# A change to a kernel

A Trainium2 kernel in Tile for eight cores. Each change is traced through the code before it is run; then its result is given, and at the end why.

## The inputs

From the reference program:

~~~python
kernel_name = 'mk_adaln_ffn_d2_seqx_r8_ce3ab3'
~~~

The reference program's inputs, by name, type and shape, before any split over the cores:

~~~text
x: bfloat16 [4, 256, 256]
fside_BxSx1_0: bfloat16 [4, 256, 1]
cond_2048: bfloat16 [4, 256]
L0_ffn_w_gate: bfloat16 [1024, 256]
L0_ffn_w_up: bfloat16 [1024, 256]
L0_ffn_w_down: bfloat16 [256, 1024]
L1_cond_W_ih: bfloat16 [256, 768]
L1_cond_W_hh: bfloat16 [256, 768]
L1_cond_b_ih: bfloat16 [768]
L1_cond_b_hh: bfloat16 [768]
L1_ffn_w_gate: bfloat16 [1024, 256]
L1_ffn_w_up: bfloat16 [1024, 256]
L1_ffn_w_down: bfloat16 [256, 1024]
L1_ffn_ln_weight: bfloat16 [1024]
~~~

## The kernel

This version passes the check below. Lines that stand in the diff are not repeated here, as marked.

~~~python
import numpy as np
import ml_dtypes
import concourse.bass as bass
import concourse.tile as tile
from concourse import mybir
from concourse.dve_ops import TENSOR_MUL_SAT
F32 = mybir.dt.float32
BF = mybir.dt.bfloat16
I32 = mybir.dt.int32
I16 = mybir.dt.int16
ENG = (mybir.EngineType.DVE, mybir.EngineType.Activation, mybir.EngineType.PE, mybir.EngineType.Pool, mybir.EngineType.SP)
A = mybir.AluOpType
ACT = mybir.ActivationFunctionType
AX = mybir.AxisListType
RG = [list(range(8))]
ROWS8 = ("core_a", "core_b", "hbm")
TOPK = 2560
NIT = 7
WIN = 0.007
BIG = 3.0e38
MAGIC23 = 1.5 * 2.0**23
def input_shard_spec():
    b = ("core_a", "core_b")
    return {
        "x": (b, None, None),
        "fside_BxSx1_0": (b, None, None),
        "cond_2048": (b, None),
        "L0_ffn_w_gate": (ROWS8, None),
        "L0_ffn_w_up": (ROWS8, None),
        "L0_ffn_w_down": (None, ROWS8),
        "L1_ffn_w_gate": (ROWS8, None),
        "L1_ffn_w_up": (ROWS8, None),
        "L1_ffn_w_down": (None, ROWS8),
    }
def kernel(tc, ins, outs):
    nc = tc.nc
    V, S, G, T = nc.vector, nc.scalar, nc.gpsimd, nc.tensor
    out = outs[0]
    eye = np.eye(128)
    one = np.ones((128, 128))
    tab_d = nc.inline_tensor(np.concatenate([eye, 1 - eye, one, one, 1 - eye], 1).astype(ml_dtypes.bfloat16), name="mask_tab")
    frac_d = nc.inline_tensor((np.arange(1, 33) / 33.0).astype(np.float32).reshape(1, 32), name="frac_tab")
# ... lines 43 to 48 stand in the diff
        nc.sync.dma_start(out=xb[:], in_=ins["x"][0, :, :].rearrange("(a p) d -> p a d", a=2))
        w0 = sb.tile([128, 768], BF, name="w0")
        nc.scalar.dma_start(out=w0[:, 0:256], in_=ins["L0_ffn_w_gate"][:, :])
        junk = sb.tile([128, 512], F32, name="junk")
        S.activation(junk[:, 0:8], ones_b[:, 0:8], ACT.Exp)
        condb = sb.tile([128, 256], BF, name="condb")
        nc.sync.dma_start(out=condb[:], in_=ins["cond_2048"][0:1, :].broadcast_to([128, 256]))
        nc.sync.dma_start(out=w0[:, 256:512], in_=ins["L0_ffn_w_up"][:, :])
        tab = sb.tile([128, 640], BF, name="tab")
        nc.sync.dma_start(out=tab[:], in_=tab_d[:, :])
        ident = tab[:, 0:128]
        fsb = sb.tile([128, 2], BF, name="fsb")
        nc.sync.dma_start(out=fsb[:], in_=ins["fside_BxSx1_0"][0, :, 0].rearrange("(a p) -> p a", a=2))
        nc.sync.dma_start(out=w0[:, 512:768].rearrange("p (c i) -> p c i", c=2), in_=ins["L0_ffn_w_down"][:, :].rearrange("(c p) i -> p c i", c=2))
        frac = sb.tile([128, 32], F32, name="frac")
        nc.sync.dma_start(out=frac[:], in_=frac_d[0:1, :].broadcast_to([128, 32]))
        w1 = sb.tile([128, 768], BF, name="w1")
        nc.sync.dma_start(out=w1[:, 0:256], in_=ins["L1_ffn_w_gate"][:, :])
        nc.sync.dma_start(out=w1[:, 256:512], in_=ins["L1_ffn_w_up"][:, :])
        nc.sync.dma_start(out=w1[:, 512:768].rearrange("p (c i) -> p c i", c=2), in_=ins["L1_ffn_w_down"][:, :].rearrange("(c p) i -> p c i", c=2))
        condT = sb.tile([128, 2], BF, name="condT")
        nc.sync.dma_start(out=condT[:], in_=ins["cond_2048"][0, :].rearrange("(c p) -> p c", c=2))
        wih = sb.tile([128, 2, 768], BF, name="wih")
        nc.sync.dma_start(out=wih[:], in_=ins["L1_cond_W_ih"][:, :].rearrange("(c p) g -> p c g", c=2))
        whh = sb.tile([128, 2, 768], BF, name="whh")
        nc.sync.dma_start(out=whh[:], in_=ins["L1_cond_W_hh"][:, :].rearrange("(c p) g -> p c g", c=2))
        bia = sb.tile([2, 768], BF, name="bia")
        nc.sync.dma_start(out=bia[0:1, :], in_=ins["L1_cond_b_ih"][:].rearrange("(o g) -> o g", o=1))
        nc.sync.dma_start(out=bia[1:2, :], in_=ins["L1_cond_b_hh"][:].rearrange("(o g) -> o g", o=1))
        bhn = sb.tile([1, 256], BF, name="bhn")
        nc.sync.dma_start(out=bhn[:], in_=ins["L1_cond_b_hh"][512:768].rearrange("(o g) -> o g", o=1))
        lnw = sb.tile([128, 1024], BF, name="lnw")
        nc.sync.dma_start(out=lnw[:], in_=ins["L1_ffn_ln_weight"][:].rearrange("(o g) -> o g", o=1).broadcast_to([128, 1024]))
        pidv = nc.vector.partition_id()
        hv = pidv % 2
        idxv = hv * pidv
        pidg = nc.gpsimd.partition_id()
# ... lines 86 to 93 stand in the diff
        V.memset(mh[:], -0.5)
        every0 = sb.tile([128, 8, 512], BF, name="every0")
        every0d = sb.tile([128, 8, 256], BF, name="every0d")
# ... lines 97 to 106 stand in the diff
            def bcast(dst, src):
                sem = cc.sems[nsem[0]]
                nsem[0] += 1
                inc = cc.remote_dma_broadcast_einops(dst, src, remote_sem=sem, repeat="R p f -> S p R f")
                cc.wait_inc(sem, inc, acquire=[dst])
            nmx = sb.tile([128, 2], F32, name="nmx")
            fs = sb.tile([128, 2], F32, name="fs")
            ex = sb.tile([128, 2, 256], F32, name="ex")
            ssum = sb.tile([128, 2], F32, name="ssum")
# ... lines 116 to 122 stand in the diff
            am = sb.tile([128, 24], BF, name="am")
            ew = sb.tile([128, 24], BF, name="ew")
            iw = sb.tile([128, 24], BF, name="iw")
            bw = sb.tile([128, 24], BF, name="bw")
            yw = sb.tile([128, 768], BF, name="yw")
            mw = sb.tile([128, 768], BF, name="mw")
            tw = sb.tile([128, 768], BF, name="tw")
            qw = sb.tile([128, 768], BF, name="qw")
            GU, DN = (0, 16), (16, 24)
            def blk(t, r):
                return t[:, 32 * r[0]:32 * r[1]].rearrange("p (b e) -> p b e", e=32)
            def flat(t, r):
                return t[:, 32 * r[0]:32 * r[1]]
            def sca(t, r):
                return t[:, r[0]:r[1]].unsqueeze(2).broadcast_to([128, r[1] - r[0], 32])
            def wq_max(r):
# ... lines 139 to 145 stand in the diff
            def wq_mul(r):
                V.custom_op(TENSOR_MUL_SAT, out=blk(yw, r), in0=blk(w0, r), in1=sca(iw, r), s0=6.0, s1=-6.0)
            def wq_exp(r):
                V.tensor_scalar(flat(mw, r).bitcast(I16), flat(yw, r).bitcast(I16), 0x7F80, None, A.bitwise_and)
                V.tensor_scalar(flat(mw, r), flat(mw, r), 1.0, 96.0, A.max, A.mult)
            def wq_add(r):
                V.tensor_tensor(flat(tw, r), flat(yw, r), flat(mw, r), A.add)
            def wq_sub(r):
                V.tensor_tensor(flat(tw, r), flat(tw, r), flat(mw, r), A.subtract)
            def wq_fin(r):
                V.tensor_tensor(blk(qw, r), blk(tw, r), sca(bw, r), A.mult)
            def wtrans(q, dst, tagp, n0, n1):
                n = n1 - n0
                p = psum(tagp, [128, 128 * n], BF)
                for i in range(n):
# ... lines 161 to 190 stand in the diff
            V.tensor_scalar(t1[:, 0:1], pc[:, 0:1], slope, 1.0 + (16384.0 - TOPK) * slope, A.mult, A.add)
            V.tensor_scalar(t1[:, 1:2], t1[:, 0:1], t0[:, 0:1], 1.0 + WIN, A.mult, A.mult)
# ... lines 193 to 201 stand in the diff
            cand = sb.tile([128, 8], F32, name="cand")
# ... lines 203 to 232 stand in the diff
                p32 = psum("pD", [128, 32])
                for i in range(8):
                    T.matmul(p32[:], ones_b[:], cmpt[:, i, :], start=(i == 0), stop=(i == 7))
                for f in fill[r]:
                    f()
# ... lines 238 to 286 stand in the diff
            iv = [sb.tile([128, 16], F32, name=f"iv{n}") for n in range(2)]
            eb = [sb.tile([128, 16], F32, name=f"eb{n}") for n in range(2)]
            yq = [sb.tile([128, 512], F32, name=f"yq{n}") for n in range(2)]
            mq = [sb.tile([128, 512], BF, name=f"mq{n}") for n in range(2)]
            qq = [sb.tile([128, 512], BF, name=f"qq{n}") for n in range(2)]
            iq = [sb.tile([128, 512], BF, name=f"iq{n}") for n in range(2)]
            def b3(t, lo=0, hi=16):
                return t[:, 32 * lo:32 * hi].rearrange("p (b e) -> p b e", e=32)
            def bb(t, lo=0, hi=16):
                return t[:, lo:hi].unsqueeze(2).broadcast_to([128, hi - lo, 32])
            def f_inter(n):
                V.tensor_tensor(inter[n][:], sg[:, 512 * n:512 * n + 512], pus[n][:], A.mult)
            def f_max(n):
                V.tensor_reduce(ab[n][:], b3(inter[n]), AX.X, A.max, apply_absolute_value=True)
            def f_scale(n):
                V.tensor_scalar(ab[n][:], ab[n][:], 2.0**-100, None, A.max)
                V.tensor_scalar(iv[n][:].bitcast(I32), ab[n][:].bitcast(I32), 0x7F800000, 0x7F800000, A.bitwise_and, A.bitwise_xor)
                V.tensor_scalar(eb[n][:].bitcast(I32), ab[n][:].bitcast(I32), 0x7F800000, None, A.bitwise_and)
            def f_mul(n):
                V.custom_op(TENSOR_MUL_SAT, out=b3(yq[n]), in0=b3(inter[n]), in1=bb(iv[n]), s0=3.75, s1=-3.75)
            def f_exp(n):
                hi16 = yq[n][:].bitcast(I16).rearrange("p (f t) -> p f t", t=2)[:, :, 1]
                V.tensor_scalar(mq[n][:].bitcast(I16), hi16, 0x7F80, None, A.bitwise_and)
                V.tensor_scalar(mq[n][:], mq[n][:], 0.5, 1.5 * 2.0**20, A.max, A.mult)
            def f_round(E, n, lo, hi):
                c = slice(32 * lo, 32 * hi)
# ... lines 313 to 342 stand in the diff
            r_ = sb.tile([128, 2, 128], BF, name="r_")
            z_ = sb.tile([128, 2, 128], F32, name="z_")
            o_ = sb.tile([128, 2, 128], BF, name="o_")
            u_ = sb.tile([128, 2, 128], BF, name="u_")
# ... lines 347 to 388 stand in the diff
            for it in range(NIT):
                prev, cur = hs[(it + 1) % 2], hs[it % 2]
                pr, pz, pn = nxt
                bs = bnds[it]
                if it > 0:
                    for pp, c, g, k in (
                        (pr, 0, 0, 0), (pr, 1, 0, 0), (pn, 0, 4, 0), (pn, 1, 4, 0), (pz, 0, 2, 0), (pz, 1, 2, 0),
                        (pr, 0, 0, 1), (pr, 1, 0, 1), (pn, 0, 4, 1), (pn, 1, 4, 1), (pz, 0, 2, 1), (pz, 1, 2, 1),
                    ):
                        hmm(pp, c, g, k, prev)
# ... lines 399 to 462 stand in the diff
                pt = psum("pA", [128, 2, 128], BF)
                for c in range(2):
                    T.transpose(pt[:, c, :], hfin[:, c, 1:129], ident)
                return pt
            ph = rowmajor()
            phf = ph[:].rearrange("p a b -> p (a b)")
            ha = sb.tile([128, 4], F32, name="ha")
            V.tensor_reduce(ha[:, 0:1], phf, AX.X, A.max, apply_absolute_value=True)
            V.tensor_scalar(ha[:, 0:1], ha[:, 0:1], 1e-5, None, A.max)
            V.reciprocal(ha[:, 1:2], ha[:, 0:1])
            V.tensor_scalar(ha[:, 1:2], ha[:, 1:2], 127.0, None, A.mult)
            sgu = sb.tile([128, 3], F32, name="sgu")
            V.tensor_scalar(sgu[:], wsc[:], ha[:, 0:1], 1.0 / 127.0, A.mult, A.mult)
            qr = sb.tile([128, 256], F32, name="qr")
# ... lines 477 to 482 stand in the diff
            qT = sb.tile([128, 2, 128], BF, name="qT")
            V.tensor_copy(qT[:], pq[:])
            hh = sb.tile([128, 1024], F32, name="hh")
            hw = sb.tile([128, 1024], F32, name="hw")
            ss = sb.tile([128, 2], F32, name="ss")
            hm = sb.tile([128, 2], F32, name="hm")
            for n in range(2):
                pg = psum("pE" if n == 0 else "pF", [128, 512])
                pu = psum("pG" if n == 0 else "pH", [128, 512])
                for k in range(2):
                    T.matmul(pg[:], qT[:, k, :], every1[:, 4 * n:4 * n + 4, 128 * k:128 * k + 128], start=(k == 0), stop=(k == 1))
                for k in range(2):
                    T.matmul(pu[:], qT[:, k, :], every1[:, 4 * n:4 * n + 4, 256 + 128 * k:384 + 128 * k], start=(k == 0), stop=(k == 1))
                sl = slice(512 * n, 512 * n + 512)
                S.activation(sg[:, sl], pg[:], ACT.Silu, scale=sgu[:, 0:1])
                V.scalar_tensor_tensor(hh[:, sl], pu[:], sgu[:, 1:2], sg[:, sl], A.mult, A.mult)
# ... lines 499 to 533 stand in the diff
~~~

## The check

Each version is built for the chip and then run in the instruction-level simulator with its race detector on. The run must end, and the outputs must be finite and agree with the reference within bounds. A version can fail by a data race, a semaphore race, a deadlock, NaN or inf, wrong values, a read of memory that it has not written, or a refusal by the build. The simulator fills memory that was never written with NaN and refuses most reads of bytes that still belong to an earlier tile. Tile gives a tile its slot at its first write; tiles of one tag take their slots in the order in which the code first writes them, while other ready work may be reordered; a deadlock over slots is found when the kernel is built.

## Change 1, to the kernel above

~~~diff
--- before.py
+++ after.py
@@ -43,6 +43,10 @@
     with tc.sbuf_pool(name="sb", bufs=1) as sb, tc.psum_pool(name="ps", bufs=1) as ps, tc.manual_schedule(engines=set(ENG)):
         def psum(tag, shape, dt=F32):
             return ps.tile(shape, dt, name=tag, tag=tag)
+        def warm(tag, n, w=512):
+            p = psum(tag, [128, 512])
+            for _ in range(n):
+                T.matmul(p[:, 0:w], tab[:, 0:128], tab[:, 128:128 + w], start=True, stop=True)
         ones_b = sb.tile([128, 128], BF, name="ones_b")
         V.memset(ones_b[:], 1.0)
         xb = sb.tile([128, 2, 256], BF, name="xb")
@@ -86,8 +90,10 @@
         idxg = (pidg % 2) * pidg
         ones_f = sb.tile([128, 128], F32, name="ones_f")
         V.memset(ones_f[:], 1.0)
-        half_f = sb.tile([128, 128], F32, name="half_f")
-        V.memset(half_f[:], 0.5)
+        half_b = sb.tile([128, 128], BF, name="half_b")
+        V.memset(half_b[:], 0.5)
+        magic = sb.tile([128, 1], F32, name="magic")
+        V.memset(magic[:], MAGIC23)
         ones_r = sb.tile([2, 128], BF, name="ones_r")
         V.memset(ones_r[:], 1.0)
         mh = sb.tile([128, 1], F32, name="mh")
@@ -97,10 +103,10 @@
         every1 = sb.tile([128, 8, 768], BF, name="every1")
         allst = sb.tile([128, 8, 3], F32, name="allst")
         bnds = [sb.tile([128, 9, 2], BF, name=f"bnd{k}") for k in range(NIT)]
-        outall = [sb.tile([128, 8, 128], BF, name=f"outall{i}") for i in range(2)]
+        outall = sb.tile([128, 8, 256], BF, name="outall")
         with tc.collective(
             replica_groups=RG,
-            shared_outs=[every0[:], every0d[:], every1[:], allst[:], outall[0][:], outall[1][:]] + [b[:] for b in bnds[1:]],
+            shared_outs=[every0[:], every0d[:], every1[:], allst[:], outall[:]] + [b[:] for b in bnds[1:]],
             sems=6 + NIT,
         ) as cc:
             nsem = [0]
@@ -116,7 +122,7 @@
             rs = sb.tile([128, 2], F32, name="rs")
             rf = sb.tile([128, 2], F32, name="rf")
             adj = sb.tile([128, 2, 256], F32, name="adj")
-            pos = sb.tile([128, 2], F32, name="pos")
+            pos = sb.tile([128, 2], BF, name="pos")
             for i in range(2):
                 V.tensor_reduce(nmx[:, i:i + 1], xb[:, i, :], AX.X, A.max, negate=True)
                 S.activation(ex[:, i, :], xb[:, i, :], ACT.Exp, bias=nmx[:, i:i + 1], accum_out=ssum[:, i:i + 1])
@@ -139,7 +145,6 @@
                 V.tensor_reduce(am[:, r[0]:r[1]], blk(w0, r), AX.X, A.max, apply_absolute_value=True)
             def wq_scale(r):
                 e = ew[:, r[0]:r[1]]
-                V.tensor_scalar(e.bitcast(I16), am[:, r[0]:r[1]].bitcast(I16), 0x7F80, None, A.bitwise_and)
                 V.tensor_scalar(e, e, 2.0**-100, None, A.max)
                 V.tensor_scalar(iw[:, r[0]:r[1]].bitcast(I16), e.bitcast(I16), -1.0, float(256 << 7), A.mult, A.add)
                 V.tensor_scalar(bw[:, r[0]:r[1]], e, 0.25, None, A.mult)
@@ -161,30 +166,31 @@
                     T.transpose(p[:, 128 * i:128 * i + 128], q[:, 128 * (n0 + i):128 * (n0 + i) + 128], ident)
                 S.activation(dst[:], p[:], ACT.Copy)
             wq_max(GU)
+            V.tensor_scalar(fs[:], fsb[:], 1.0 / 16.0, None, A.mult)
+            V.reciprocal(rs[:], ssum[:])
             condm = sb.tile([128, 2, 256], BF, name="condm")
             V.tensor_tensor(condm[:], condb[:].unsqueeze(1).broadcast_to([128, 2, 256]), tab[:, 128:640].rearrange("p (a d) -> p a d", a=2), A.mult)
-            V.tensor_scalar(fs[:], fsb[:], 1.0 / 16.0, None, A.mult)
-            V.reciprocal(rs[:], ssum[:])
-            wq_scale(GU)
             V.tensor_tensor(rf[:], rs[:], fs[:], A.mult)
+            V.tensor_scalar(ew[:, 0:16].bitcast(I16), am[:, 0:16].bitcast(I16), 0x7F80, None, A.bitwise_and)
             for i in range(2):
                 V.scalar_tensor_tensor(adj[:, i, :], ex[:, i, :], rf[:, i:i + 1], condm[:, i, :], A.mult, A.mult)
                 S.activation(junk[:, 256 * i:256 * i + 256], adj[:, i, :], ACT.Relu, accum_out=pos[:, i:i + 1])
+            wq_scale(GU)
             adjf = adj[:].rearrange("p a b -> p (a b)")
             wq_mul(GU)
             pm = psum("pB", [128, 8])
             for i in range(2):
-                T.matmul(pm[:, 0:1], ones_f[:], pos[:, i:i + 1], start=(i == 0), stop=(i == 1))
+                T.matmul(pm[:, 0:1], ones_b[:], pos[:, i:i + 1], start=(i == 0), stop=(i == 1))
             t0 = sb.tile([128, 2], F32, name="t0")
             V.tensor_scalar(t0[:, 0:1], pm[:, 0:1], 5.90 / 65536.0, None, A.mult)
             V.tensor_scalar(t0[:, 1:2], pm[:, 0:1], -5.90 / 65536.0, None, A.mult)
-            cnt = sb.tile([128, 2], F32, name="cnt")
+            cnt = sb.tile([128, 2], BF, name="cnt")
             cj = sb.tile([128, 512], BF, name="cj")
             V.tensor_scalar(cj[:, 0:256], adj[:, 0, :], t0[:, 0:1], 0.0, A.is_ge, A.add, accum_out=cnt[:, 0:1])
             S.activation(junk[:, 0:256], adj[:, 1, :], ACT.Sign, bias=t0[:, 1:2], accum_out=cnt[:, 1:2])
             pc = psum("pD", [128, 8])
-            T.matmul(pc[:, 0:1], ones_f[:], cnt[:, 0:1], start=True, stop=False)
-            T.matmul(pc[:, 0:1], half_f[:], cnt[:, 1:2], start=False, stop=True)
+            T.matmul(pc[:, 0:1], ones_b[:], cnt[:, 0:1], start=True, stop=False)
+            T.matmul(pc[:, 0:1], half_b[:], cnt[:, 1:2], start=False, stop=True)
             wq_exp(GU)
             slope = 1.0 / (1.32 * TOPK)
             t1 = sb.tile([128, 4], F32, name="t1")
@@ -193,9 +199,20 @@
             V.tensor_scalar(t1[:, 2:3], t1[:, 0:1], t0[:, 1:2], 1.0 + WIN, A.mult, A.mult)
             V.tensor_scalar(t1[:, 3:4], t1[:, 0:1], t0[:, 0:1], 1.0 - WIN, A.mult, A.mult)
             hi, nhi, lo = t1[:, 1:2], t1[:, 2:3], t1[:, 3:4]
-            hc = sb.tile([128, 1], F32, name="hc")
-            S.activation(junk[:], adjf, ACT.Sign, bias=nhi, accum_out=hc[:])
+            hc = sb.tile([128, 2], BF, name="hc")
+            for i in range(2):
+                S.activation(junk[:, 0:256], adj[:, i, :], ACT.Sign, bias=nhi, accum_out=hc[:, i:i + 1])
             S.activation(junk[:, 0:8], ones_b[:, 0:8], ACT.Silu)
+            wst = sb.tile([128, 1], F32, name="wst")
+            offs = sb.tile([128, 3, 32], F32, name="offs")
+            pw = sb.tile([128, 3], F32, name="pw")
+            nw = sb.tile([128, 3], F32, name="nw")
+            G.tensor_tensor(wst[:], hi, lo, A.subtract)
+            for r in range(3):
+                G.tensor_scalar(offs[:, r, :], frac[:], wst[:], 33.0 ** -r, A.mult, A.mult)
+            for r in range(3):
+                G.tensor_scalar(nw[:, r:r + 1], wst[:], -(33.0 ** -(r + 1)), None, A.mult)
+                G.tensor_scalar(pw[:, r:r + 1], wst[:], 33.0 ** -(r + 1), None, A.mult)
             mskd = sb.tile([128, 512], F32, name="mskd")
             V.scalar_tensor_tensor(mskd[:], adjf, hi, adjf, A.is_lt, A.mult)
             wq_add(GU)
@@ -203,30 +220,21 @@
             V.max(cand[:], mskd[:])
             wq_sub(GU)
             ph_ = psum("pB", [128, 8])
-            T.matmul(ph_[:, 0:1], half_f[:], hc[:], start=True, stop=True)
-            wst = sb.tile([128, 4], F32, name="wst")
-            V.tensor_tensor(wst[:, 3:4], hi, lo, A.subtract)
-            wq_fin(GU)
+            for i in range(2):
+                T.matmul(ph_[:, 0:1], half_b[:], hc[:, i:i + 1], start=(i == 0), stop=(i == 1))
             mine0 = sb.tile([128, 512], BF, name="mine0")
-            wtrans(qw, mine0, "pA", 0, 4)
             kk = sb.tile([128, 1], F32, name="kk")
-            V.tensor_scalar(kk[:], ph_[:, 0:1], -1.0, TOPK - 32768.0, A.mult, A.add)
             cnd = [sb.tile([128, 8], F32, name=f"cnd{r}") for r in range(3)]
             V.tensor_scalar(cnd[0][:], cand[:], lo, None, A.subtract)
-            offs = sb.tile([128, 3, 32], F32, name="offs")
-            nw = sb.tile([128, 3], F32, name="nw")
-            for r in range(3):
-                V.tensor_scalar(offs[:, r, :], frac[:], wst[:, 3:4], 33.0 ** -r, A.mult, A.mult)
-            for r in range(3):
-                V.tensor_scalar(nw[:, r:r + 1], wst[:, 3:4], -(33.0 ** -(r + 1)), None, A.mult)
+            V.tensor_scalar(kk[:], ph_[:, 0:1], -1.0, TOPK - 32768.0, A.mult, A.add)
             cmpt = sb.tile([128, 8, 32], BF, name="cmpt")
             jj = sb.tile([128, 3], F32, name="jj")
             j32 = sb.tile([128, 32], F32, name="j32")
             lox = sb.tile([128, 3], F32, name="lox")
             fill = [
+                [lambda: wq_fin(GU), lambda: wtrans(qw, mine0, "pA", 0, 4)],
                 [lambda: wq_max(DN)],
-                [lambda: wq_scale(DN), lambda: wq_mul(DN)],
-                [lambda: wq_exp(DN)],
+                [lambda: V.tensor_scalar(ew[:, 16:24].bitcast(I16), am[:, 16:24].bitcast(I16), 0x7F80, None, A.bitwise_and), lambda: wq_scale(DN)],
             ]
             for r in range(3):
                 V.tensor_tensor(cmpt[:], cnd[r][:].unsqueeze(2).broadcast_to([128, 8, 32]), offs[:, r, :].unsqueeze(1).broadcast_to([128, 8, 32]), A.is_ge)
@@ -238,49 +246,65 @@
                 V.tensor_scalar(j32[:], p32[:], kk[:], 0.0, A.is_ge, A.add, accum_out=jj[:, r:r + 1])
                 if r < 2:
                     V.scalar_tensor_tensor(cnd[r + 1][:], jj[:, r:r + 1].broadcast_to([128, 8]), nw[:, r:r + 1], cnd[r][:], A.mult, A.add)
-                    V.scalar_tensor_tensor(lox[:, r:r + 1], jj[:, r:r + 1], nw[:, r:r + 1], lo if r == 0 else lox[:, 0:1], A.mult, A.subtract)
-                    if r == 0:
-                        V.tensor_scalar(lox[:, 0:1], lox[:, 0:1], -1.0, None, A.mult)
-                else:
-                    V.scalar_tensor_tensor(lox[:, 2:3], jj[:, 2:3], nw[:, 2:3], lox[:, 1:2], A.mult, A.add)
-            thr = sb.tile([128, 1], F32, name="thr")
-            V.tensor_scalar(thr[:], lox[:, 2:3], -1.0, None, A.mult)
+                V.scalar_tensor_tensor(lox[:, r:r + 1], jj[:, r:r + 1], pw[:, r:r + 1], lo if r == 0 else lox[:, r - 1:r], A.mult, A.add)
+            thr = lox[:, 2:3]
             bcast(every0[:], mine0[:])
+            st = sb.tile([128, 3], F32, name="st")
+            for i in range(3):
+                S.activation(junk[:, 0:256], w1[:, 256 * i:256 * i + 256], ACT.Abs, accum_out=st[:, i:i + 1])
+            bcast(allst[:], st[:])
             mask = sb.tile([128, 256], BF, name="mask")
-            V.tensor_scalar(mask[:], adj[:, bass.ds(hv, 1), :].rearrange("p o d -> p (o d)"), thr[:], None, A.is_ge)
+            V.tensor_scalar(mask[:], adj[:, bass.ds(hv, 1), :].rearrange("p o d -> p (o d)"), thr, None, A.is_ge)
             pmt = psum("pB", [128, 2, 128], BF)
             for k in range(2):
                 T.transpose(pmt[:, k, :], mask[:, 128 * k:128 * k + 128], ident)
             maskT = sb.tile([128, 2, 128], BF, name="maskT")
+            wq_mul(DN)
+            V.tensor_copy(maskT[:], pmt[:])
+            wq_exp(DN)
             wq_add(DN)
-            V.tensor_copy(maskT[:], pmt[:])
             wq_sub(DN)
             wq_fin(DN)
+            stt = sb.tile([128, 3], F32, name="stt")
+            V.tensor_reduce(stt[:], allst[:].rearrange("p r f -> p f r"), AX.X, A.add)
             pgs = [psum("pE", [128, 512]), psum("pF", [128, 512])]
             pus = [psum("pG", [128, 512]), psum("pH", [128, 512])]
+            mine0d = sb.tile([128, 256], BF, name="mine0d")
+            sg = sb.tile([128, 1024], F32, name="sg")
+            xo = sb.tile([128, 256], BF, name="xo")
+            G.tensor_copy(xo[:], xb[:, bass.ds(pidg % 2, 1), :].rearrange("p o d -> p (o d)"))
+            pxt = psum("pD", [128, 2, 128], BF)
             for n in range(2):
                 for k in range(2):
                     T.matmul(pgs[n][:], maskT[:, k, :], every0[:, 4 * n:4 * n + 4, 128 * k:128 * k + 128], start=(k == 0), stop=(k == 1))
                 for k in range(2):
                     T.matmul(pus[n][:], maskT[:, k, :], every0[:, 4 * n:4 * n + 4, 256 + 128 * k:384 + 128 * k], start=(k == 0), stop=(k == 1))
-            mine0d = sb.tile([128, 256], BF, name="mine0d")
-            sg = sb.tile([128, 1024], F32, name="sg")
-            S.activation(sg[:, 0:512], pgs[0][:], ACT.Silu)
+                S.activation(sg[:, 512 * n:512 * n + 512], pgs[n][:], ACT.Silu)
             wtrans(qw, mine0d, "pC", 4, 6)
-            S.activation(sg[:, 512:1024], pgs[1][:], ACT.Silu)
-            S.activation(junk[:, 0:8], ones_b[:, 0:8], ACT.Sigmoid)
             bcast(every0d[:], mine0d[:])
-            xo = sb.tile([128, 256], BF, name="xo")
-            G.tensor_copy(xo[:], xb[:, bass.ds(pidg % 2, 1), :].rearrange("p o d -> p (o d)"))
-            pxt = psum("pD", [128, 2, 128], BF)
+            pst = psum("pB", [128, 8])
+            T.matmul(pst[:, 0:3], ones_f[:], stt[:], start=True, stop=True)
             for k in range(2):
                 T.transpose(pxt[:, k, :], xo[:, 128 * k:128 * k + 128], ident)
             xT = sb.tile([128, 2, 128], F32, name="xT")
             S.activation(xT[:], pxt[:], ACT.Copy)
-            st = sb.tile([128, 3], F32, name="st")
-            for i in range(3):
-                S.activation(junk[:, 0:256], w1[:, 256 * i:256 * i + 256], ACT.Abs, accum_out=st[:, i:i + 1])
-            bcast(allst[:], st[:])
+            S.activation(junk[:, 0:8], ones_b[:, 0:8], ACT.Sigmoid)
+            wsc = sb.tile([128, 3], F32, name="wsc")
+            thp = sb.tile([128, 3], F32, name="thp")
+            thn = sb.tile([128, 3], F32, name="thn")
+            tern = sb.tile([128, 768], BF, name="tern")
+            tpos = sb.tile([128, 768], BF, name="tpos")
+            tneg = sb.tile([128, 768], BF, name="tneg")
+            mine1 = sb.tile([128, 768], BF, name="mine1")
+            def l1_scales():
+                V.tensor_scalar(wsc[:], pst[:, 0:3], 1.0 / 262144.0, 1e-5, A.mult, A.max)
+                V.tensor_scalar(thp[:], wsc[:], 0.5, None, A.mult)
+                V.tensor_scalar(thn[:], wsc[:], -0.5, None, A.mult)
+            def l1_tern(i):
+                sl = slice(256 * i, 256 * i + 256)
+                G.tensor_scalar(tpos[:, sl], w1[:, sl], thp[:, i:i + 1], None, A.is_gt)
+                G.tensor_scalar(tneg[:, sl], w1[:, sl], thn[:, i:i + 1], None, A.is_lt)
+                G.tensor_tensor(tern[:, sl], tpos[:, sl], tneg[:, sl], A.subtract)
             iqT = sb.tile([128, 8, 128], BF, name="iqT")
             inter = [sb.tile([128, 512], F32, name=f"inter{n}") for n in range(2)]
             ab = [sb.tile([128, 16], F32, name=f"ab{n}") for n in range(2)]
@@ -313,30 +337,11 @@
                 E.tensor_tensor(yq[n][:, c], yq[n][:, c], mq[n][:, c], A.add)
                 E.tensor_tensor(qq[n][:, c], yq[n][:, c], mq[n][:, c], A.subtract)
                 E.tensor_tensor(b3(iq[n], lo, hi), b3(qq[n], lo, hi), bb(eb[n], lo, hi), A.mult)
-            ptq = [psum("pA", [128, 4, 128], BF), psum("pC", [128, 4, 128], BF)]
+            ptq = psum("pA", [128, 8, 128], BF)
             def f_trans(n, h):
                 for j in range(2 * h, 2 * h + 2):
-                    T.transpose(ptq[n][:, j, :], iq[n][:, 128 * j:128 * j + 128], ident)
-                S.activation(iqT[:, 4 * n + 2 * h:4 * n + 2 * h + 2, :], ptq[n][:, 2 * h:2 * h + 2, :], ACT.Copy)
-            f_inter(0)
-            f_max(0)
-            f_inter(1)
-            f_scale(0)
-            f_max(1)
-            f_mul(0)
-            f_exp(0)
-            f_round(G, 0, 9, 16)
-            f_scale(1)
-            f_mul(1)
-            f_exp(1)
-            f_round(G, 1, 14, 16)
-            f_round(V, 0, 0, 9)
-            f_round(V, 1, 0, 7)
-            f_round(V, 1, 7, 14)
-            f_trans(0, 0)
-            f_trans(1, 0)
-            f_trans(0, 1)
-            f_trans(1, 1)
+                    T.transpose(ptq[:, 4 * n + j, :], iq[n][:, 128 * j:128 * j + 128], ident)
+                S.activation(iqT[:, 4 * n + 2 * h:4 * n + 2 * h + 2, :], ptq[:, 4 * n + 2 * h:4 * n + 2 * h + 2, :], ACT.Copy)
             inn = sb.tile([128, 2, 128], BF, name="inn")
             gib = sb.tile([128, 4, 128], BF, name="gib")
             hs = [sb.tile([128, 2, 129], BF, name=f"hs{i}") for i in range(2)]
@@ -347,42 +352,59 @@
             v_ = sb.tile([128, 2, 128], BF, name="v_")
             n_ = sb.tile([128, 2, 128], BF, name="n_")
             b_ = sb.tile([128, 2, 128], BF, name="b_")
+            def gates(i):
+                return [psum(("pC", "pA")[i], [128, 2, 128]), psum(("pE", "pF")[i], [128, 2, 128]), psum(("pG", "pH")[i], [128, 2, 128])]
+            pi = psum("pB", [128, 2, 128])
+            nxt = gates(0)
+            def gru_bias():
+                for c in range(2):
+                    T.matmul(nxt[2][:, c, :], bhn[:, 128 * c:128 * c + 128], ones_r[0:1, :], start=True, stop=True)
+                for c in range(2):
+                    T.matmul(nxt[0][:, c, :], bia[:, 128 * c:128 * c + 128], ones_r[:, :], start=True, stop=False)
+                for c in range(2):
+                    T.matmul(pi[:, c, :], bia[0:1, 512 + 128 * c:640 + 128 * c], ones_r[0:1, :], start=True, stop=False)
+                for c in range(2):
+                    T.matmul(nxt[1][:, c, :], bia[:, 256 + 128 * c:384 + 128 * c], ones_r[:, :], start=True, stop=False)
+            f_inter(0)
+            l1_scales()
+            f_max(0)
+            l1_tern(0)
+            f_inter(1)
+            f_scale(0)
+            f_mul(0)
+            f_max(1)
+            f_exp(0)
+            f_round(G, 0, 10, 16)
+            f_scale(1)
+            f_mul(1)
+            l1_tern(1)
+            f_round(V, 0, 0, 10)
+            f_exp(1)
+            warm("pF", 8)
+            f_trans(0, 0)
+            f_round(V, 1, 0, 8)
+            f_trans(0, 1)
+            f_trans(1, 0)
+            f_round(V, 1, 8, 16)
+            l1_tern(2)
+            warm("pF", 3)
+            gru_bias()
+            f_trans(1, 1)
             x1T = sb.tile([128, 2, 128], BF, name="x1T")
-            pys = [psum("pE", [128, 128]), psum("pF", [128, 128])]
+            pys = psum("pD", [128, 2, 128])
             order = (0, 1, 4, 5, 2, 3, 6, 7)
-            for k in order:
-                for c in range(2):
-                    T.matmul(pys[c][:], every0d[:, k, 128 * c:128 * c + 128], iqT[:, k, :], start=(k == order[0]), stop=(k == order[-1]))
             for c in range(2):
-                V.scalar_tensor_tensor(x1T[:, c, :], pys[c][:], 0.5, xT[:, c, :], A.mult, A.add)
-            def gates():
-                return (
-                    [psum("pA", [128, 128]), psum("pC", [128, 128])],
-                    [psum("pE", [128, 128]), psum("pF", [128, 128])],
-                    [psum("pG", [128, 128]), psum("pH", [128, 128])],
-                )
+                for k in order:
+                    T.matmul(pys[:, c, :], every0d[:, k, 128 * c:128 * c + 128], iqT[:, k, :], start=(k == order[0]), stop=(k == order[-1]))
+            for c in range(2):
+                V.scalar_tensor_tensor(x1T[:, c, :], pys[:, c, :], 0.5, xT[:, c, :], A.mult, A.add)
             def hmm(pp, c, g, k, rhs):
                 gs = slice(128 * (g + c), 128 * (g + c) + 128)
-                T.matmul(pp[c][:], whh[:, k, gs], rhs[:, k, 0:128], start=False, stop=(k == 1))
-            pi = psum("pB", [128, 2, 128])
-            nxt = gates()
-            for c in range(2):
-                T.matmul(nxt[2][c][:], bhn[:, 128 * c:128 * c + 128], ones_r[0:1, :], start=True, stop=True)
-            for c in range(2):
-                T.matmul(nxt[0][c][:], bia[:, 128 * c:128 * c + 128], ones_r[:, :], start=True, stop=False)
-            for c in range(2):
+                T.matmul(pp[:, c, :], whh[:, k, gs], rhs[:, k, 0:128], start=False, stop=(k == 1))
+            for pp, g in ((nxt[0], 0), (pi, 4), (nxt[1], 2)):
                 for k in range(2):
-                    T.matmul(nxt[0][c][:], wih[:, k, 128 * c:128 * c + 128], x1T[:, k, :], start=False, stop=(k == 1))
-            for c in range(2):
-                gs = slice(512 + 128 * c, 640 + 128 * c)
-                T.matmul(pi[:, c, :], bia[0:1, gs], ones_r[0:1, :], start=True, stop=False)
-                for k in range(2):
-                    T.matmul(pi[:, c, :], wih[:, k, gs], x1T[:, k, :], start=False, stop=(k == 1))
-            for c in range(2):
-                gs = slice(256 + 128 * c, 384 + 128 * c)
-                T.matmul(nxt[1][c][:], bia[:, gs], ones_r[:, :], start=True, stop=False)
-                for k in range(2):
-                    T.matmul(nxt[1][c][:], wih[:, k, gs], x1T[:, k, :], start=False, stop=(k == 1))
+                    for c in range(2):
+                        T.matmul(pp[:, c, :], wih[:, k, 128 * (g + c):128 * (g + c) + 128], x1T[:, k, :], start=False, stop=(k == 1))
             for k in range(NIT):
                 G.tensor_copy(bnds[k][:, 0, :], condT[:])
             G.memset(bnds[0][:, 1:9, :], 0.0)
@@ -399,64 +421,42 @@
                     bcast(bs[:, 1:9, :], prev[:, :, 128])
                 G.tensor_copy(cur[:, :, 0], bs[:, bass.ds(idxg, 1), :].rearrange("p o c -> p (o c)"))
                 for c in range(2):
-                    S.activation(r_[:, c, :], pr[c][:], ACT.Sigmoid)
-                for c in range(2):
-                    V.tensor_tensor(u_[:, c, :], r_[:, c, :], pn[c][:], A.mult)
+                    S.activation(r_[:, c, :], pr[:, c, :], ACT.Sigmoid)
+                for c in range(2):
+                    V.tensor_tensor(u_[:, c, :], r_[:, c, :], pn[:, c, :], A.mult)
                 for c in range(2):
                     V.tensor_tensor(v_[:, c, :], u_[:, c, :], inn[:, c, :] if it else pi[:, c, :], A.add)
                 for c in range(2):
-                    S.activation(o_[:, c, :], pz[c][:], ACT.Sigmoid, scale=-1.0)
-                S.activation(z_[:, 0, :], pz[0][:], ACT.Sigmoid)
+                    S.activation(o_[:, c, :], pz[:, c, :], ACT.Sigmoid, scale=-1.0)
+                S.activation(z_[:, 0, :], pz[:, 0, :], ACT.Sigmoid)
                 S.activation(n_[:, 0, :], v_[:, 0, :], ACT.Tanh)
                 S.activation(n_[:, 1, :], v_[:, 1, :], ACT.Tanh)
-                S.activation(z_[:, 1, :], pz[1][:], ACT.Sigmoid)
+                S.activation(z_[:, 1, :], pz[:, 1, :], ACT.Sigmoid)
                 if it == 0:
-                    for c in range(2):
-                        V.tensor_copy(gib[:, c, :], nxt[0][c][:])
-                V.tensor_tensor(b_[:, 0, :], o_[:, 0, :], n_[:, 0, :], A.mult)
-                V.tensor_tensor_scan(cur[:, 0, 1:129], z_[:, 0, :], b_[:, 0, :], bs[:, bass.ds(idxv, 1), 0], A.mult, A.add)
-                V.tensor_tensor(b_[:, 1, :], o_[:, 1, :], n_[:, 1, :], A.mult)
-                V.tensor_tensor_scan(cur[:, 1, 1:129], z_[:, 1, :], b_[:, 1, :], bs[:, bass.ds(idxv, 1), 1], A.mult, A.add)
+                    V.tensor_copy(gib[:, 0:2, :], pr[:])
+                for c in range(2):
+                    V.tensor_tensor(b_[:, c, :], o_[:, c, :], n_[:, c, :], A.mult)
+                for c in range(2):
+                    V.tensor_tensor_scan(cur[:, c, 1:129], z_[:, c, :], b_[:, c, :], bs[:, bass.ds(idxv, 1), c], A.mult, A.add)
                 if it == 0:
-                    for c in range(2):
-                        V.tensor_copy(gib[:, 2 + c, :], nxt[1][c][:])
+                    V.tensor_copy(gib[:, 2:4, :], pz[:])
                     V.tensor_copy(inn[:], pi[:])
                     pyr = psum("pD", [128, 256])
                     for k in range(8):
                         T.matmul(pyr[:], iqT[:, k, :], every0d[:, k, :], start=(k == 0), stop=(k == 7))
                 if it + 1 < NIT:
-                    nxt = gates()
+                    nxt = gates((it + 1) % 2)
+                    T.matmul(nxt[0][:], ident, gib[:, 0:2, :], start=True, stop=False)
                     for c in range(2):
-                        T.matmul(nxt[0][c][:], ident, gib[:, c, :], start=True, stop=False)
-                    for c in range(2):
-                        T.matmul(nxt[2][c][:], bhn[:, 128 * c:128 * c + 128], ones_r[0:1, :], start=True, stop=False)
-                    for c in range(2):
-                        T.matmul(nxt[1][c][:], ident, gib[:, 2 + c, :], start=True, stop=False)
+                        T.matmul(nxt[2][:, c, :], bhn[:, 128 * c:128 * c + 128], ones_r[0:1, :], start=True, stop=False)
+                    T.matmul(nxt[1][:], ident, gib[:, 2:4, :], start=True, stop=False)
                 if it == 0:
                     x1r = sb.tile([128, 256], F32, name="x1r")
                     V.scalar_tensor_tensor(x1r[:], pyr[:], 0.5, xo[:], A.mult, A.add)
-                    stt = sb.tile([128, 3], F32, name="stt")
-                    V.tensor_reduce(stt[:], allst[:].rearrange("p r f -> p f r"), AX.X, A.add)
-                    pst = psum("pB", [128, 8])
-                    T.matmul(pst[:, 0:3], ones_f[:], stt[:], start=True, stop=True)
-                    wsc = sb.tile([128, 3], F32, name="wsc")
-                    V.tensor_scalar(wsc[:], pst[:, 0:3], 1.0 / 262144.0, 1e-5, A.mult, A.max)
-                    thp = sb.tile([128, 3], F32, name="thp")
-                    V.tensor_scalar(thp[:], wsc[:], 0.5, None, A.mult)
-                    thn = sb.tile([128, 3], F32, name="thn")
-                    V.tensor_scalar(thn[:], wsc[:], -0.5, None, A.mult)
-                    tern = sb.tile([128, 768], BF, name="tern")
-                    tpos = sb.tile([128, 768], BF, name="tpos")
-                    tneg = sb.tile([128, 768], BF, name="tneg")
-                if 0 < it < 4:
-                    sl = slice(256 * (it - 1), 256 * it)
-                    G.tensor_scalar(tpos[:, sl], w1[:, sl], thp[:, it - 1:it], None, A.is_gt)
-                    G.tensor_scalar(tneg[:, sl], w1[:, sl], thn[:, it - 1:it], None, A.is_lt)
-                    G.tensor_tensor(tern[:, sl], tpos[:, sl], tneg[:, sl], A.subtract)
-                if it == 4:
-                    mine1 = sb.tile([128, 768], BF, name="mine1")
                     wtrans(tern, mine1, "pB", 0, 6)
                     bcast(every1[:], mine1[:])
+                else:
+                    warm("pD", 2)
             hfin = hs[(NIT - 1) % 2]
             S.activation(junk[:, 0:8], ones_b[:, 0:8], ACT.Silu)
             def rowmajor():
@@ -477,6 +477,7 @@
             V.tensor_scalar(qr[:], phf, ha[:, 1:2], MAGIC23, A.mult, A.add)
             qb = sb.tile([128, 256], BF, name="qb")
             V.tensor_scalar(qb[:], qr[:], MAGIC23, None, A.subtract)
+            warm("pD", 5)
             pq = psum("pC", [128, 2, 128], BF)
             for c in range(2):
                 T.transpose(pq[:, c, :], qb[:, 128 * c:128 * c + 128], ident)
@@ -499,35 +500,39 @@
                 S.activation(junk[:], hh[:, sl], ACT.Square, accum_out=ss[:, n:n + 1])
                 V.tensor_tensor(hw[:, sl], hh[:, sl], lnw[:, sl], A.mult)
                 V.tensor_reduce(hm[:, n:n + 1], hw[:, sl], AX.X, A.max, apply_absolute_value=True)
+            warm("pD", 12)
             f5 = sb.tile([128, 8], F32, name="f5")
-            V.tensor_tensor(f5[:, 0:1], ss[:, 0:1], ss[:, 1:2], A.add)
-            V.tensor_scalar(f5[:, 0:1], f5[:, 0:1], 1.0 / 1024.0, 1e-6, A.mult, A.add)
-            rsq = sb.tile([128, 1], F32, name="rsq")
-            G.tensor_tensor(rsq[:], f5[:, 0:1], mh[:], A.pow)
+            sq = sb.tile([128, 3], F32, name="sq")
+            ph5 = sb.tile([128, 1], F32, name="ph5")
+            G.memset(ph5[:], 0.5)
+            G.tensor_tensor(sq[:, 0:1], ss[:, 0:1], ss[:, 1:2], A.add)
+            G.tensor_scalar(sq[:, 1:2], sq[:, 0:1], 1.0 / 1024.0, 1e-6, A.mult, A.add)
+            G.tensor_tensor(sq[:, 2:3], sq[:, 1:2], ph5[:], A.pow)
             V.tensor_tensor(f5[:, 1:2], hm[:, 0:1], hm[:, 1:2], A.max)
-            V.tensor_scalar(f5[:, 2:3], f5[:, 1:2], rsq[:], 1e-5, A.mult, A.max)
+            V.tensor_scalar(f5[:, 2:3], sq[:, 2:3], 1e-5, f5[:, 1:2], A.mult, A.max)
             V.reciprocal(f5[:, 3:4], f5[:, 2:3])
-            V.tensor_scalar(f5[:, 4:5], f5[:, 3:4], rsq[:], 127.0, A.mult, A.mult)
-            V.tensor_scalar(f5[:, 5:6], f5[:, 2:3], wsc[:, 2:3], 1.0 / 127.0, A.mult, A.mult)
+            V.tensor_scalar(f5[:, 4:5], f5[:, 3:4], 127.0, None, A.mult)
             q2 = sb.tile([128, 1024], BF, name="q2")
             q2T = sb.tile([128, 8, 128], BF, name="q2T")
-            po = [psum("pD", [128, 128]), psum("pB", [128, 128])]
-            for n in range(2):
-                sl = slice(512 * n, 512 * n + 512)
-                V.tensor_scalar(hw[:, sl], hw[:, sl], f5[:, 4:5], MAGIC23, A.mult, A.add)
+            S.activation(hw[:, 512:1024], hw[:, 512:1024], ACT.Identity, scale=f5[:, 4:5], bias=magic[:])
+            V.tensor_scalar(hw[:, 0:512], hw[:, 0:512], f5[:, 4:5], MAGIC23, A.mult, A.add)
+            V.reciprocal(f5[:, 5:6], sq[:, 2:3])
+            pts = [psum("pA", [128, 4, 128], BF), psum("pC", [128, 4, 128], BF)]
             for n in range(2):
                 sl = slice(512 * n, 512 * n + 512)
                 V.tensor_scalar(q2[:, sl], hw[:, sl], MAGIC23, None, A.subtract)
-                pt = psum("pA" if n == 0 else "pC", [128, 4, 128], BF)
                 for j in range(4):
-                    T.transpose(pt[:, j, :], q2[:, 512 * n + 128 * j:512 * n + 128 * j + 128], ident)
-                S.activation(q2T[:, 4 * n:4 * n + 4, :], pt[:], ACT.Copy)
+                    T.transpose(pts[n][:, j, :], q2[:, 512 * n + 128 * j:512 * n + 128 * j + 128], ident)
+            V.tensor_scalar(f5[:, 6:7], f5[:, 2:3], f5[:, 5:6], 1.0 / 127.0, A.mult, A.mult)
+            V.tensor_tensor(f5[:, 7:8], f5[:, 6:7], wsc[:, 2:3], A.mult)
+            S.activation(q2T[:, 0:4, :], pts[0][:], ACT.Copy)
+            V.tensor_copy(q2T[:, 4:8, :], pts[1][:])
+            po = [psum("pD", [128, 128]), psum("pB", [128, 128])]
             ob = sb.tile([128, 2, 128], BF, name="ob")
             for c in range(2):
                 cs = slice(128 * c, 128 * c + 128)
                 for k in range(8):
                     T.matmul(po[c][:], q2T[:, k, :], every1[:, k, 512 + 128 * c:640 + 128 * c], start=(k == 0), stop=(k == 7))
-                V.scalar_tensor_tensor(ob[:, c, :], po[c][:], f5[:, 5:6], x1r[:, cs], A.mult, A.add)
-                bcast(outall[c][:], ob[:, c, :])
-        for c in range(2):
-            nc.sync.dma_start(out=out.rearrange("b (h p) d -> p (b h) d", h=2)[:, :, 128 * c:128 * c + 128], in_=outall[c][:])
+                V.scalar_tensor_tensor(ob[:, c, :], po[c][:], f5[:, 7:8], x1r[:, cs], A.mult, A.add)
+                bcast(outall[:, :, cs], ob[:, c, :])
+        nc.sync.dma_start(out=out.rearrange("b (h p) d -> p (b h) d", h=2), in_=outall[:])
~~~

### Trace

1. Hunks in order.
   - `warm(tag, n)` writes throwaway matmuls into a tag's bank.
   - `half_f` becomes `half_b` (bf16), `magic` is new, and the two `outall` tiles become one [128, 8, 256] tile.
   - `pos`, `cnt` and `hc` become bf16, with `hc` split into two halves.
   - The exponent AND leaves `wq_scale`. `offs`, `nw` and the new `pw` move to Pool.
   - `fill` is reordered, `lox` drops its negation, and `thr` is a view of `lox`.
   - `st`/`allst`, `stt`, `pst` and the ternary work move earlier.
   - `ptq` takes one bank (pA), and `pys` one bank (pD).
   - Gates become one [128, 2, 128] bank per gate, alternating pC/pA, pE/pF and pG/pH. Biases are hoisted into `gru_bias`.
   - `gib` is copied two columns at a time. `every1` is sent at it = 0.
   - The tail uses `sq`, `ph5`, a ScalarE `Identity`, and `po` scaled by `f5[:, 7:8]`.

2. bf16 statistics. Does rounding spoil the counts? `cnt[:, 0:1]` counts 256 elements, so it lies in 0..256. `cnt[:, 1:2]` and each `hc` column are sign sums in -256..256. Every such integer is exact in bf16, and matmul accumulation is fp32. `pos` does round, but it only sets the first guess `t0`; the count is then taken against that same `t0`. Values hold. Whether the builder objects to a bf16 `accum_out` is not settled by the printed lines; the Trainium skill does not say.

3. Threshold. Before, r = 0 gave -(jj·nw - lo) = lo + jj·step. Now `lox = jj*pw + lo` with pw = step, and r = 1, 2 add to `lox[:, r - 1:r]`. `thr = lox[:, 2:3]` is the same quantity. `wst`, `offs`, `nw` and `pw` are SBUF tiles on Pool, written before V's first read of them. No change of result.

4. Weight quantisation order. `ew[:, 0:16]` is written by the AND before `wq_scale(GU)`, and `ew[:, 16:24]` in `fill[2]` just before `wq_scale(DN)`. `wq_max(DN)` is in `fill[1]`, earlier. `wq_fin(GU)` and the `mine0` transposes run in `fill[0]`, before `bcast(every0[:], mine0[:])`. All producers come first.

5. Slots, one per tag, by first write.
   - pB: pm, ph_, pmt, pst, pi, the `tern` transposes, po[1]. `pst` is read in `l1_scales()`, called before `gru_bias()` first writes `pi`. `pi` is last read by the `inn` copy, before the it = 0 transposes.
   - pD: pc, three p32, pxt, pys, pyr, warm tiles, po[0]. Each that is read is read before its successor's first write.
   - pF: pgs[1], two warms, gates(1), `pg` for n = 1. pA: mine0, ptq, gates(1), `pt`, pts[0].
   - No tile is used after a successor's first write, so no slot cycle appears.
   - `warm` reads `tab[:, 128:640]`, and tab has 640 columns.

6. Collectives. The broadcasts are every0, allst, every0d, every1, six boundaries and two outputs: 12 semaphores of 6 + 7 = 13. The two output halves write disjoint columns of `outall`, each with its own semaphore and `acquire`, and the store comes after both. What `allst` waits for, `w1` and the ScalarE sums among it, is traced before `stt`, so V's wait for `stt` closes no circle.

7. `ptq` and `pys` in one bank. `ptq` holds 8·128 bf16 = 2048 bytes, exactly one bank; transposes do not accumulate. `pys` needs care: a start clears the bank's bits. The loop now has c outside k, so for c = 0 all eight matmuls finish before c = 1 starts and clears. c = 0's data remains, since only bits are cleared. Closed by `for c in range(2): for k in order`.

8. Gates in one bank. Does the same hold for the biases? `gru_bias` issues:
   `T.matmul(nxt[0][:, c, :], bia[...], ones_r[:, :], start=True, stop=False)` for c = 0, then c = 1.
   The tile is 2·128·4 = 1024 bytes in bank pC. The Trainium skill, on PSUM, states that a `first_mm` matmul clears the written-bits of the whole 2 KiB bank in its quadrants, whichever columns it writes, and that a later matmul without it overwrites where the bit is clear.
   - c = 0 start: columns 0..127 hold the bias, bits set.
   - c = 1 start: all the bank's bits clear; columns 128..255 hold the bias with bits set. Columns 0..127 keep data but with clear bits.
   - Then the input matmuls, k outer and c inner, all `start=False`: k = 0, c = 0 overwrites columns 0..127, and the bias is gone. k = 0, c = 1 adds onto its bias. k = 1 adds in both.
   So the r gate's features 0..127 lack `b_ih + b_hh`.

9. The other banks at it = 0. `pi` (pB) has the same pattern with `bia[0:1, 512...]`: c = 0 loses its input bias. `nxt[1]` (pE) has it with `bia[:, 256...]`: c = 0 of z loses its bias. The removed lines used a bank per c for r and z, and for `pi` finished c = 0 before c = 1 started; that protection went with them. `nxt[2]` is only read at it = 0, so its c = 0 data survives there.

10. Later trips. For it = 0, `gates(1)` gives pA, pF, pH. `T.matmul(nxt[0][:], ident, gib[:, 0:2, :], start=True, stop=False)` is one matmul over both halves, so its bits stay set; but `gib` was copied from the biasless banks and carries the loss forward. `nxt[2]` again has two starts, then at it = 1 `hmm(pn, 0, 4, 0, prev)` without a start overwrites c = 0, losing `bhn`. The same holds for it = 2..6. Issue order does not help: the same skill page has TensorE's matmuls complete in program order, and the starts precede.

11. Tail. `f5[:, 2:3]` = max(1e-5·rms, hm); 127 over it equals the old scale. `f5[:, 7:8]` = that · (1/rms)/127 · `wsc[:, 2:3]`, equal to the old factor. `Identity` with `magic` as bias gives the same rounding, by a fused multiply-add. `ph5` is written by Pool before the `pow`.

12. Weighing. On the chip the loss in steps 8 to 10 occurs on every schedule, raises no error and stays finite: half the GRU's features lose r, z and n biases. It escapes only if the drawn biases are zero or too small to matter, which the printed lines do not show. The bf16 accumulate outputs are a lesser possibility of refusal. The forecast is finite but wrong output.

Verdict before the run: it gives wrong values (chance of passing: 22 in 100).

### Result

The version was refused by the build.

~~~text
ValueError: Not accumulating in float32! This might be a precision bug. Fix or silence `with nc.allow_low_precision(reason=...):`
~~~

## Trying a fix

The message refuses a sum that is not kept in float32; it names no line. The change declares `pos`, `cnt` and `hc` as BF and passes them as `accum_out=` to the Relu, the `is_ge` count and the two Sign passes. Step 2 argued that the counts are exact but left the build's view open. The other printed sums go to F32 tiles. The first of these calls is the Relu into `pos`. This repair accumulates in F32 and still gives the bf16 matmuls bf16 operands, so each tile becomes F32 and a copy rounds the finished sums; returning to `half_f` would drop that aim. Steps 8 to 10 hold a second fault: two starts in one bank. There only c = 0 may start, which leaves c = 1 on cleared bits.

~~~diff
--- before.py
+++ after.py
@@ -123,5 +123,6 @@
             rf = sb.tile([128, 2], F32, name="rf")
             adj = sb.tile([128, 2, 256], F32, name="adj")
-            pos = sb.tile([128, 2], BF, name="pos")
+            pos = sb.tile([128, 2], F32, name="pos")
+            posb = sb.tile([128, 2], BF, name="posb")
             for i in range(2):
                 V.tensor_reduce(nmx[:, i:i + 1], xb[:, i, :], AX.X, A.max, negate=True)
@@ -179,17 +180,20 @@
             adjf = adj[:].rearrange("p a b -> p (a b)")
             wq_mul(GU)
+            V.tensor_copy(posb[:], pos[:])
             pm = psum("pB", [128, 8])
             for i in range(2):
-                T.matmul(pm[:, 0:1], ones_b[:], pos[:, i:i + 1], start=(i == 0), stop=(i == 1))
+                T.matmul(pm[:, 0:1], ones_b[:], posb[:, i:i + 1], start=(i == 0), stop=(i == 1))
             t0 = sb.tile([128, 2], F32, name="t0")
             V.tensor_scalar(t0[:, 0:1], pm[:, 0:1], 5.90 / 65536.0, None, A.mult)
             V.tensor_scalar(t0[:, 1:2], pm[:, 0:1], -5.90 / 65536.0, None, A.mult)
-            cnt = sb.tile([128, 2], BF, name="cnt")
+            cnt = sb.tile([128, 2], F32, name="cnt")
+            cntb = sb.tile([128, 2], BF, name="cntb")
             cj = sb.tile([128, 512], BF, name="cj")
             V.tensor_scalar(cj[:, 0:256], adj[:, 0, :], t0[:, 0:1], 0.0, A.is_ge, A.add, accum_out=cnt[:, 0:1])
             S.activation(junk[:, 0:256], adj[:, 1, :], ACT.Sign, bias=t0[:, 1:2], accum_out=cnt[:, 1:2])
             pc = psum("pD", [128, 8])
-            T.matmul(pc[:, 0:1], ones_b[:], cnt[:, 0:1], start=True, stop=False)
-            T.matmul(pc[:, 0:1], half_b[:], cnt[:, 1:2], start=False, stop=True)
+            V.tensor_copy(cntb[:], cnt[:])
+            T.matmul(pc[:, 0:1], ones_b[:], cntb[:, 0:1], start=True, stop=False)
+            T.matmul(pc[:, 0:1], half_b[:], cntb[:, 1:2], start=False, stop=True)
             wq_exp(GU)
             slope = 1.0 / (1.32 * TOPK)
@@ -200,5 +204,6 @@
             V.tensor_scalar(t1[:, 3:4], t1[:, 0:1], t0[:, 0:1], 1.0 - WIN, A.mult, A.mult)
             hi, nhi, lo = t1[:, 1:2], t1[:, 2:3], t1[:, 3:4]
-            hc = sb.tile([128, 2], BF, name="hc")
+            hc = sb.tile([128, 2], F32, name="hc")
+            hcb = sb.tile([128, 2], BF, name="hcb")
             for i in range(2):
                 S.activation(junk[:, 0:256], adj[:, i, :], ACT.Sign, bias=nhi, accum_out=hc[:, i:i + 1])
@@ -220,7 +225,8 @@
             V.max(cand[:], mskd[:])
             wq_sub(GU)
+            V.tensor_copy(hcb[:], hc[:])
             ph_ = psum("pB", [128, 8])
             for i in range(2):
-                T.matmul(ph_[:, 0:1], half_b[:], hc[:, i:i + 1], start=(i == 0), stop=(i == 1))
+                T.matmul(ph_[:, 0:1], half_b[:], hcb[:, i:i + 1], start=(i == 0), stop=(i == 1))
             mine0 = sb.tile([128, 512], BF, name="mine0")
             kk = sb.tile([128, 1], F32, name="kk")
@@ -361,9 +367,9 @@
                     T.matmul(nxt[2][:, c, :], bhn[:, 128 * c:128 * c + 128], ones_r[0:1, :], start=True, stop=True)
                 for c in range(2):
-                    T.matmul(nxt[0][:, c, :], bia[:, 128 * c:128 * c + 128], ones_r[:, :], start=True, stop=False)
-                for c in range(2):
-                    T.matmul(pi[:, c, :], bia[0:1, 512 + 128 * c:640 + 128 * c], ones_r[0:1, :], start=True, stop=False)
-                for c in range(2):
-                    T.matmul(nxt[1][:, c, :], bia[:, 256 + 128 * c:384 + 128 * c], ones_r[:, :], start=True, stop=False)
+                    T.matmul(nxt[0][:, c, :], bia[:, 128 * c:128 * c + 128], ones_r[:, :], start=(c == 0), stop=False)
+                for c in range(2):
+                    T.matmul(pi[:, c, :], bia[0:1, 512 + 128 * c:640 + 128 * c], ones_r[0:1, :], start=(c == 0), stop=False)
+                for c in range(2):
+                    T.matmul(nxt[1][:, c, :], bia[:, 256 + 128 * c:384 + 128 * c], ones_r[:, :], start=(c == 0), stop=False)
             f_inter(0)
             l1_scales()
@@ -449,5 +455,5 @@
                     T.matmul(nxt[0][:], ident, gib[:, 0:2, :], start=True, stop=False)
                     for c in range(2):
-                        T.matmul(nxt[2][:, c, :], bhn[:, 128 * c:128 * c + 128], ones_r[0:1, :], start=True, stop=False)
+                        T.matmul(nxt[2][:, c, :], bhn[:, 128 * c:128 * c + 128], ones_r[0:1, :], start=(c == 0), stop=False)
                     T.matmul(nxt[1][:], ident, gib[:, 2:4, :], start=True, stop=False)
                 if it == 0:
~~~

All three sums now end in F32 tiles, so the refusal should go. The copies follow their producers and precede the matmuls, and the counts stay exact in bf16. Three [128, 2] bf16 tiles cost a few bytes of SBUF. In each shared gate bank the c = 0 start clears all columns, and c = 1 then overwrites, so no bias is lost. What remains is a fault in the many moved lines that the early refusal hid, such as a race or another refusal. A pass is somewhat likelier than not. Chance of passing: 66 in 100.

The patched version stopped with an error in the simulator.

~~~text
concourse.bass_interp.WorkerFailure: Worker process crashed during simulation: 1 (exit code 1), 2 (exit code 1), 3 (exit code 1), 8 (exit code 1)
Worker 1 raised RuntimeError: I-506: start=False matmul into pC_407 outside an open accumulation group in that PSUM bank (none started, already stopped, or the data belongs to another group): missing start=True?
(The other workers' errors are in this exception's `raised`, and on stderr.)
~~~

### A second try, on top of the first

The build accepted the F32 sums, so that fault is gone; the bank part of the first patch fell short. The simulator wants each of these `start=False` matmuls inside an open group that owns its data. `pC_407` is likely `nxt[0]`, or a later gate tile of that tag. One printed slip fits. With `stop=(k == 1)` the c = 0 matmul stops the group before the c = 1, k = 1 matmul adds to it; `hmm` does the same on later trips. The repair needs no stop before both halves are complete; here it also puts one start over both halves. A zero matmul [128, 2, 128] opens `nxt[0]`, `pi`, `nxt[1]` and the later `nxt[2]`, and another closes each gate. The biases stay hoisted.

~~~diff
--- before.py
+++ after.py
@@ -97,4 +97,8 @@
         ones_r = sb.tile([2, 128], BF, name="ones_r")
         V.memset(ones_r[:], 1.0)
+        zero_r = sb.tile([1, 2, 128], BF, name="zero_r")
+        V.memset(zero_r[:], 0.0)
+        def edge(p, first):
+            T.matmul(p[:], ones_r[0:1, :], zero_r[:], start=first, stop=not first)
         mh = sb.tile([128, 1], F32, name="mh")
         V.memset(mh[:], -0.5)
@@ -367,9 +371,15 @@
                     T.matmul(nxt[2][:, c, :], bhn[:, 128 * c:128 * c + 128], ones_r[0:1, :], start=True, stop=True)
                 for c in range(2):
-                    T.matmul(nxt[0][:, c, :], bia[:, 128 * c:128 * c + 128], ones_r[:, :], start=(c == 0), stop=False)
-                for c in range(2):
-                    T.matmul(pi[:, c, :], bia[0:1, 512 + 128 * c:640 + 128 * c], ones_r[0:1, :], start=(c == 0), stop=False)
-                for c in range(2):
-                    T.matmul(nxt[1][:, c, :], bia[:, 256 + 128 * c:384 + 128 * c], ones_r[:, :], start=(c == 0), stop=False)
+                    if c == 0:
+                        edge(nxt[0], True)
+                    T.matmul(nxt[0][:, c, :], bia[:, 128 * c:128 * c + 128], ones_r[:, :], start=False, stop=False)
+                for c in range(2):
+                    if c == 0:
+                        edge(pi, True)
+                    T.matmul(pi[:, c, :], bia[0:1, 512 + 128 * c:640 + 128 * c], ones_r[0:1, :], start=False, stop=False)
+                for c in range(2):
+                    if c == 0:
+                        edge(nxt[1], True)
+                    T.matmul(nxt[1][:, c, :], bia[:, 256 + 128 * c:384 + 128 * c], ones_r[:, :], start=False, stop=False)
             f_inter(0)
             l1_scales()
@@ -407,9 +417,12 @@
             def hmm(pp, c, g, k, rhs):
                 gs = slice(128 * (g + c), 128 * (g + c) + 128)
-                T.matmul(pp[:, c, :], whh[:, k, gs], rhs[:, k, 0:128], start=False, stop=(k == 1))
+                T.matmul(pp[:, c, :], whh[:, k, gs], rhs[:, k, 0:128], start=False, stop=False)
+                if c == 1 and k == 1:
+                    edge(pp, False)
             for pp, g in ((nxt[0], 0), (pi, 4), (nxt[1], 2)):
                 for k in range(2):
                     for c in range(2):
-                        T.matmul(pp[:, c, :], wih[:, k, 128 * (g + c):128 * (g + c) + 128], x1T[:, k, :], start=False, stop=(k == 1))
+                        T.matmul(pp[:, c, :], wih[:, k, 128 * (g + c):128 * (g + c) + 128], x1T[:, k, :], start=False, stop=False)
+                edge(pp, False)
             for k in range(NIT):
                 G.tensor_copy(bnds[k][:, 0, :], condT[:])
@@ -455,5 +468,7 @@
                     T.matmul(nxt[0][:], ident, gib[:, 0:2, :], start=True, stop=False)
                     for c in range(2):
-                        T.matmul(nxt[2][:, c, :], bhn[:, 128 * c:128 * c + 128], ones_r[0:1, :], start=(c == 0), stop=False)
+                        if c == 0:
+                            edge(nxt[2], True)
+                        T.matmul(nxt[2][:, c, :], bhn[:, 128 * c:128 * c + 128], ones_r[0:1, :], start=False, stop=False)
                     T.matmul(nxt[1][:], ident, gib[:, 2:4, :], start=True, stop=False)
                 if it == 0:
~~~

Every shared gate bank now has one full-width start, additions onto set bits, and one full-width stop after both halves. That satisfies a check made by bank as well as one made by element, and adding zero changes no value. `zero_r` takes 512 bytes on one partition, and no semaphore or bank is added. The remaining risk is a later fault that the crash hid, in the tail, the broadcasts or the moved ternary work, so a pass is likely but not assured. Chance of passing: 77 in 100.

The patched version passed the check.

The run confirms that F32 sums and the `edge` matmuls satisfy the check; the version was not run on a chip. The bf16 operands and hoisted biases stay, at the price of extra matmuls and three copies. "Every shared gate bank", like the first try's "In each shared gate bank", is false: at `it == 0`, `nxt[2]` keeps two `start=True, stop=True` matmuls, harmless while nothing adds to it. "On one partition" understates `zero_r`: the allocator reserves its bytes on all 128.

## Why change 1 failed

The deciding rule comes from the builder's message: the sum that an `activation` writes through `accum_out` must be float32 unless low precision is expressly allowed. Before the change `pos`, `cnt` and `hc` were `F32`, and that protected the `activation` calls that write them through `accum_out=`.

The second fault, in the shared gate banks, has two rules. On the chip, steps 8 to 10 hold: a start clears the written-bits of the whole bank, so the c = 1 bias start drops the c = 0 bias from the sum. `start=(c == 0)` would meet that rule, because c = 1 then overwrites where its bits are clear. The simulator asks for more of these matmuls: each `start=False` one here must fall in a group that is open in its bank, and that group must own any data that the matmul adds to. The `edge` matmuls serve only that demand, since on the chip the first try's starts were enough and a stop has no observable effect. The early stop of c = 0 broke this. Before the change, r, z and n had a bank for each c, and `pi` finished c = 0 before c = 1 started.

On a chip. The build refuses this version, so no program exists and nothing reaches a chip.

The trace in hindsight. Step 2 is right as far as it goes but stopped short. It tested only the arithmetic of the bf16 `accum_out` targets and left the builder's view as "not settled by the printed lines". The check's own list of failures includes "a refusal by the build", and `pos`, `cnt` and `hc` had all been `F32` before. That was reason to rank refusal first. Step 12 placed it below wrong values, although a build refusal comes before any run.

The fault of steps 8 to 10 rests on the PSUM page's zero-region rule; no run showed its effect on the outputs, because no version with that fault reached a comparison. The first try's `start=(c == 0)` fits that rule, but the simulator refused a matmul in a bank of tag `pC`. The patched version opens each shared gate bank that is added to with one start over both halves and stops it once, after both are complete.

Step 11 is too strong where it says "the same rounding": the ScalarE `Identity` rounds once, while the Vector multiply and add are two fp32 operations, so a value near a tie may round differently. The passing run shows only that the outputs stay within bounds.

To carry over. When a change makes the tile behind an `accum_out` anything but float32, check whether the builder permits it before weighing the arithmetic, because the builder refuses first. When two halves come to share a PSUM bank, check each start and each stop against the whole bank.
